# Graph network layer with normalised nodes, filtered edge messages and residual output

A Trainium2 kernel in Tile, and a series of changes to it. Each change is traced through the code, then its result is given.

Node rows are normalised, projected on TensorE and stored in DRAM as three BF16 parts, while `step` walks the edges in chunks of 512 and runs each stage for a chunk some steps ahead. Per chunk a filter network runs on TensorE and ScalarE through PSUM, neighbour rows are picked by a 0/1 matmul, and the VectorE product is scattered by GpSimd DMAs into the slot table of a segment. `Collect` loads those slots back, sums four blocks at a time into a PSUM tile `acc`, and `keep` moves or adds the sums into `kept["agg"]`. During the last segment the generators made by `finish` read the sums, apply the output network and store `out`; `go` resumes one of them by one stage. The accesses to each tile in the order of the code give the dependencies and the release of slots, and `flag` selects the slower `anyway` path when a bound was missed.

## The inputs

The reference program's inputs, by name, type and shape:

~~~text
x: float32 [12500, 128]
src: int32 [412500]
dst: int32 [412500]
edge_attr_20: float32 [412500, 20]
edge_weight: float32 [412500]
L0_gnn_W_in2f: float32 [128, 128]
L0_gnn_W_f1: float32 [20, 128]
L0_gnn_b_f1: float32 [128]
L0_gnn_W_f2: float32 [128, 128]
L0_gnn_b_f2: float32 [128]
L0_gnn_W_o1: float32 [128, 128]
L0_gnn_b_o1: float32 [128]
L0_gnn_W_o2: float32 [128, 128]
L0_gnn_b_o2: float32 [128]
~~~

## The kernel

This version passes the check below. Parts that the changes do not touch are left out, as marked.

~~~python
from contextlib import ExitStack
import concourse.bass as bass
import concourse.tile as tile
from concourse import mybir
from concourse.ap import dram_disjoint_views
from concourse.masks import make_identity
from concourse._compat import with_exitstack
F32 = mybir.dt.float32
BF16 = mybir.dt.bfloat16
F16 = mybir.dt.float16
I32 = mybir.dt.int32
AF = mybir.ActivationFunctionType
ALU = mybir.AluOpType
PSUM = bass.MemoryType.PSUM
P = 128
TG = 16
CH = 512
NCHUNK = TG * P // CH
QT = CH // P
SEGS = (68, 52, 30, 14, 14, 8, 8, 8)
RW = P + 1
VIEWS = 16
BG = 8
ZR = 8
ZN = 1
WR = 32
UT = 6
BIG = float(1 << 11)
EPS = 1e-5
FIRST = 64
NEAR = 2 * P
def ceil_div(a, b):
    return -(-a // b)
@with_exitstack
def gnn_kernel(
# ... lines 36 to 54 left out
):
    nc = tc.nc
    N, D = x.shape
    NG, _, RBF, _ = f_t.shape
    NT = NG * TG
    assert D == P and src_t.shape == (P, NT)
    NTILE = ceil_div(N, P)
    SUMT = ceil_div(N + P, P)
    parts = next(n for n in range(3, SUMT + 1) if SUMT % n == 0)
    const = ctx.enter_context(tc.tile_pool(name="const", bufs=1))
    NBLK = NTILE
    NFLAG = 6 * len(SEGS) + 9
    QB = QT * NBLK
    assert sum(SEGS) == NG
    NCH = ceil_div(n_edges, CH)
    class Segment:
        def __init__(self, k):
# ... lines 72 to 79 left out
            def low(m):
                return max(0, int(m - 5 * m ** 0.5)) // ZR * ZR
# ... lines 82 to 87 left out
            self.cleared = self.c0 + (self.c1 - self.c0) // 2 if k == 0 else self.c0
        def tiles(self, b):
            return self.T + (self.b0 <= b < self.b1)
        def row(self, b):
            return (b * self.T + min(max(b - self.b0, 0), self.b1 - self.b0)) * P
    def sbuf(name, shape, dtype=F32):
        return const.tile(shape, dtype, name=name)
    def spread(t, n):
        return t[:, None, :].to_broadcast([t.shape[0], n, P])
    QN = QT * P
    NQ = ceil_div(N, QN)
    NC = NG * NCHUNK
    NPART = ceil_div(NC, P)
    WP = 3 * WR
# ... lines 102 to 105 left out
    table_of = []
    for c in range(NC):
        n = c * CH * N // n_edges
        table_of.append(0 if n < QN - NEAR - P else min(n // QN, NQ - 1) + 1)
    ident = sbuf("ident", [P, P])
    eps = sbuf("eps", [P, 1])
    half = sbuf("half", [P, 1])
    win, wf1, wf2, wo1, wo2 = (sbuf(n, [P, P]) for n in ("win", "wf1", "wf2", "wo1", "wo2"))
    bf1, nbf1, bo1 = (sbuf(n, [P, 1]) for n in ("bf1", "nbf1", "bo1"))
    bf2, bo2 = (sbuf(n, [P, P]) for n in ("bf2", "bo2"))
    before = sbuf("before", [P, P])
    spare = sbuf("spare", [P, 1])
    prow = sbuf("prow", [WP, CH], BF16)
    ones = sbuf("ones", [P, 1])
    flag = sbuf("flag", [1, 1], I32)
    after = sbuf("after", [P, P], F16)
    rest_of = sbuf("rest_of", [P, P], F16)
    ones_b = sbuf("ones_b", [P, P], BF16)
    turn = sbuf("turn", [P, NCHUNK, QT])
    places = sbuf("places", [P, P])
    bf2_p = sbuf("bf2_p", [3, P], BF16)
    zero = sbuf("zero", [P, ZR * RW])
    bad = sbuf("bad", [1, NFLAG])
    none = sbuf("none", [P, 3 * P], BF16)
    h3 = tc.dram_tile([NTILE * P, 3 * P], BF16, name="h3")
    h3_t = [tc.dram_tile([r, 3 * P], BF16, name=f"h3_{i}") for i, (_, r) in enumerate(tables)]
    rel_d = tc.dram_tile([NC, CH], BF16, name="rel_d")
    sums = tc.dram_tile([SUMT * P, P], F32, name="sums")
    segs = [Segment(k) for k in range(len(SEGS))]
    ln = ctx.enter_context(tc.tile_pool(name="ln", bufs=2))
    state = ctx.enter_context(tc.tile_pool(name="state", bufs=1))
    early_room = state.tile([P, NTILE * P], F32, name="early_room", tag="agg")
    parts_c = [(c0, min(P, NC - c0)) for c0 in range(0, NC, P)]
    dc = [early_room[:, k * CH:(k + 1) * CH].bitcast(I32) for k in range(NPART)]
    rel = early_room[:, NPART * CH:NPART * CH * 3 // 2 + CH].bitcast(BF16)
# ... lines 141 to 144 left out
    def early_row(k):
        return early_room[0:1, rows_at + k * NC:rows_at + (k + 1) * NC]
    first = early_row(0).bitcast(I32)
    base, last_w, strays, kept_in = (early_row(k) for k in range(1, 5))
    def load_x(q):
        n = min(QT, NTILE - q * QT)
        full = min(n, N // P - q * QT)
        xb = ln.tile([P, QT, P], F32, name="xb")
        if full < n:
            nc.vector.memset(xb[:, full:n, :], 0.0)
            nc.sync.dma_start(xb[:N % P, full, :], x[q * QN + full * P:N, :])
        if full:
            nc.sync.dma_start(xb[:, :full, :], x[q * QN:q * QN + full * P, :]
                              .rearrange("(c p) f -> p c f", p=P))
        return xb
    def first_load(i):
        h = heads[i]
        nc.sync.dma_start(first[:, h], dst_c[h, 0:1].rearrange("c o -> o c"))
    def bounds(i):
        h = heads[i]
        c0 = h.start
        while c0 < h.stop:
            t = table_of[c0]
            c1 = next((c for c in range(c0, h.stop) if table_of[c] != t), h.stop)
            nc.gpsimd.memset(base[:, c0:c1], float(tables[t][0]))
            nc.gpsimd.memset(last_w[:, c0:c1], float(tables[t][1] - WR))
            c0 = c1
    def shift(i):
        h = heads[i]
        nc.vector.tensor_sub(strays[:, h], first[:, h], base[:, h])
        nc.vector.tensor_scalar(kept_in[:, h], strays[:, h], 0.0, None, op0=ALU.max)
        nc.vector.tensor_tensor(kept_in[:, h], kept_in[:, h], last_w[:, h], op=ALU.min)
        nc.vector.tensor_copy(shifts[i], kept_in[:, h])
        nc.vector.tensor_tensor(strays[:, h], strays[:, h], kept_in[:, h], op=ALU.not_equal)
        nc.vector.tensor_reduce(bad[:, NFLAG - 1 - i:NFLAG - i], strays[:, h],
                                axis=mybir.AxisListType.X, op=ALU.max)
    def part_load(k):
        c0, n = parts_c[k]
        nc.sync.dma_start(dc[k][:n, :], dst_c[c0:c0 + n, :])
    def relative(k):
        n = parts_c[k][1]
        d0 = ln.tile([P, 1], F32, name="d0")
        nc.vector.tensor_copy(d0[:n, :], dc[k][:n, 0:1])
        nc.vector.tensor_scalar(rel[:n, k, :], dc[k][:n, :], d0[:n, :], None, op0=ALU.subtract)
    def rel_store(k):
        c0, n = parts_c[k]
        nc.sync.dma_start(rel_d[c0:c0 + n, :], rel[:n, k, :])
    def ranges(psum):
        ends = ln.tile([P, 2, NPART], F32, name="ends", bufs=1)
# ... lines 194 to 200 left out
        worst = ln.tile([P, 1], F32, name="worst_rel", bufs=1)
        nc.vector.tensor_reduce(worst, ends, axis=mybir.AxisListType.XY, op=ALU.max)
        nbad = psum.tile([P, QT, P], F32, name="nbad", tag="acc")[:1, 0, :1]
        nc.tensor.matmul(nbad, worst, ones, start=True, stop=True)
        nc.vector.tensor_copy(bad[:, NFLAG - 3:NFLAG - 2], nbad)
    def constants():
        early[0] = load_x(0)
        part_load(0)
        first_load(0)
        nc.sync.dma_start(win, w_in2f)
        for j in range(NCHUNK):
            nc.sync.dma_start(wf1[32 * j:32 * j + RBF, :], w_f1)
        nc.scalar.preload_act_table_set("natural_log_exp_and_others")
        nc.scalar.dma_start(bf1, b_f1[:, None])
        nc.scalar.dma_start(wf2, w_f2)
        nc.scalar.dma_start(bf2, b_f2[None, :].to_broadcast([P, P]))
        make_identity(nc, ident)
        bounds(0)
        prow_i = early_room[:WP, rows_at + 5 * NC:rows_at + 5 * NC + CH].bitcast(I32)
        nc.gpsimd.iota(prow_i, pattern=[[0, CH]], base=0, channel_multiplier=43)
        nc.gpsimd.iota(places, pattern=[[1, P]], base=0, channel_multiplier=0,
                       allow_small_or_imprecise_dtypes=True)
        nc.gpsimd.memset(after, 1.0)
        nc.gpsimd.affine_select(out=after, in_=after, compare_op=ALU.is_ge, fill=0.0, base=-1,
                                pattern=[[1, P]], channel_multiplier=-1)
        nc.gpsimd.memset(zero, 0.0)
        nc.gpsimd.memset(before, 1.0)
        nc.gpsimd.affine_select(out=before, in_=before, compare_op=ALU.is_ge, fill=0.0, base=-1,
                                pattern=[[-1, P]], channel_multiplier=1)
        nc.gpsimd.iota(spare, pattern=[[1, 1]], base=N, channel_multiplier=1,
                       allow_small_or_imprecise_dtypes=True)
        bounds(1)
        nc.vector.memset(eps, EPS)
        nc.vector.memset(half, 0.5)
        nc.vector.memset(bad, 0.0)
        nc.vector.memset(rel[:, NPART - 1, :], 0.0)
        nc.vector.memset(ones, 1.0)
        nc.vector.memset(none, 0.0)
        nc.vector.memset(ones_b, 1.0)
        for t in range(QT):
            nc.vector.memset(turn[:, :, t:t + 1], -1.0 if t % 2 else 1.0)
        nc.vector.tensor_scalar(prow_i, prow_i, 7, None, op0=ALU.logical_shift_right)
        nc.vector.tensor_copy(prow, prow_i)
        nc.vector.scalar_tensor_tensor(after, ident, BIG, after, op0=ALU.mult, op1=ALU.add)
        nc.vector.tensor_scalar(rest_of, after, -1.0, 1.0, op0=ALU.mult, op1=ALU.add)
    def biases(psum):
        nc.vector.tensor_scalar(nbf1, bf1, -1.0, None, op0=ALU.mult)
        left = ln.tile([1, P], F32, name="bf2_left", bufs=1)
        b12 = psum.tile([P, QT, P], F32, name="b12", tag="acc")[0:1, 0, :]
        nc.tensor.matmul(b12, bf1, wf2, start=True, stop=True)
        nc.vector.tensor_add(left, b12, bf2[0:1, :])
        for k in range(3):
            part = ln.tile([1, P], BF16, name="bf2_part", bufs=3)
            nc.vector.tensor_copy(part, left)
            if k < 2:
                nc.vector.tensor_sub(left, left, part)
            nc.sync.dma_start(bf2_p[k:k + 1, :], part)
    def late_loads():
        nc.sync.dma_start(wo1, w_o1)
        nc.sync.dma_start(wo2, w_o2)
        nc.sync.dma_start(bo1, b_o1[:, None])
        nc.sync.dma_start(bo2, b_o2[None, :].to_broadcast([P, P]))
    early = {}
    def make_h(q, psum):
# ... lines 265 to 270 left out
        st = ln.tile([P, QT, 6], F32, name="st")
        mv = ln.tile([P, QT, 2], F32, name="mv")
# ... lines 273 to 275 left out
        rs = ln.tile([P, QT], F32, name="rs")
# ... lines 277 to 279 left out
        ve = ln.tile([P, QT], F32, name="ve")
        nc.vector.tensor_scalar(ve[:, :n], mv[:, :n, 1], EPS, -0.5, op0=ALU.add, op1=ALU.mult)
        r2 = ln.tile([P, QT], F32, name="r2")
# ... lines 283 to 290 left out
        xps = psum.tile([P, QT, P], F32, name="xps", tag="acc")
        for i in range(n):
            nc.tensor.transpose(xps[:, i, :], xb[:, i, :], ident)
        xT = ln.tile([P, QT, P], F32, name="xT")
        nc.scalar.activation(xT[:, :n, :], xps[:, :n, :], AF.Relu)
        yield
        hps = psum.tile([P, QT, P], F32, name="hps", tag="acc")
        for i in range(n):
            nc.tensor.matmul(hps[:, i, :], xT[:, i, :], win, start=True, stop=True)
        hb = ln.tile([P, QT, 3, P], BF16, name="hb")
        nc.scalar.activation(hb[:, :n, 0, :], hps[:, :n, :], AF.Copy)
        yield
        left = ln.tile([P, QT, P], F32, name="left")
# ... lines 304 to 307 left out
        for (b, rows), table in zip(tables, h3_t):
            lo = max(0, b - q * QN) // P
            hi = min(n, (b + rows - q * QN) // P)
            if lo < hi:
# ... lines 312 to 315 left out
                if b + rows == QN:
                    yield
            if q == NQ - 1:
                for r in range(NTILE * P - b, rows, P):
                    if r >= 0:
                        nc.sync.dma_start(table[r:r + P, :], none)
        nc.sync.dma_start(
            h3[q * QN:q * QN + n * P, :].rearrange("(c p) f -> p c f", p=P),
            hb[:, :n, :, :].rearrange("p c k f -> p c (k f)"))
        yield
    def softplus_parts(a, r, z, bias):
        nc.scalar.activation(a, z, AF.Abs, bias=bias)
        nc.scalar.activation(r, z, AF.Relu, bias=bias)
    def softplus_end(a, r):
        softplus_logs(a)
        nc.vector.tensor_add(r, r, a)
    def softplus_logs(a):
        nc.scalar.activation(a, a, AF.Exp, scale=-1.0)
        nc.scalar.activation(a, a, AF.Ln, bias=half, scale=0.5)
    def finish(t0, n, sT, quad, psum):
        n0 = t0 * P
        full = min(n, N // P - t0)
        rest = N - n0 - full * P if full < n else 0
        xo = quad.tile([P, QT, P], F32, name="xo", bufs=6)
        pieces = []
        if full:
            pieces.append((P, slice(0, full), slice(n0, n0 + full * P)))
        if rest:
            pieces.append((rest, slice(full, n), slice(n0 + full * P, N)))
        for p, cs, rows in pieces:
            nc.sync.dma_start(xo[:p, cs, :], x[rows, :].rearrange("(c p) f -> p c f", p=p))
        yield
        z = psum.tile([P, 2, CH], F32, name="z_out", tag="z")[:, 0, :n * P]
        nc.tensor.matmul(z, wo1, sT, start=True, stop=True)
        a_n = quad.tile([P, 2, CH], F32, name="a_out", tag="a", bufs=2)[:, 0, :n * P]
        r_n = quad.tile([P, 2, CH], F32, name="r_out", tag="r", bufs=3)[:, 0, :n * P]
        softplus_parts(a_n, r_n, z, bo1)
        softplus_logs(a_n)
        yield
        nc.vector.tensor_add(r_n, r_n, a_n)
        for p, cs, rows in pieces:
            xi = xo[:p, cs, :]
            nc.vector.tensor_add(xi, xi, spread(bo2[:p, :], xi.shape[1]))
        yield
        v = psum.tile([P, QT, P], F32, name="v_out", tag="v", bufs=3)
        for i in range(n):
            nc.tensor.matmul(v[:, i, :], r_n[:, i * P:(i + 1) * P], wo2, start=True, stop=True)
        yield
        for p, cs, rows in pieces:
            xi = xo[:p, cs, :]
            nc.vector.tensor_add(xi, xi, v[:p, cs, :])
        yield
        for p, cs, rows in pieces:
            nc.sync.dma_start(out[rows, :].rearrange("(c p) f -> p c f", p=p), xo[:p, cs, :])
    def anyway(edge, quad, psum):
        none = edge.tile([P, SUMT // parts * P], F32, name="none", bufs=1)
        nc.vector.memset(none, 0.0)
        rows = sums[:, :].rearrange("(p a c) f -> a p (c f)", p=P, a=parts)
        for a in range(parts):
            nc.sync.dma_start(rows[a], none)
        with tc.For_i(0, NG, 1) as g:
            f = edge.tile([P, CH], F32, name="f")
            for j in range(NCHUNK):
                nc.sync.dma_start(f[32 * j:32 * j + RBF, :],
                                  f_t[bass.ds(g, 1), j].rearrange("b k n -> k (b n)"))
            ends = []
            for name, t in (("src", src_t), ("dst", dst_t)):
                e = edge.tile([P, TG], I32, name=name)
                nc.sync.dma_start(e, t[:, bass.ds(g * TG, TG)])
                ends.append(e)
            rcut = edge.tile([P, TG], F32, name="rcut")
            nc.sync.dma_start(rcut, rcut_t[:, bass.ds(g * TG, TG)])
            src = edge.tile([P, TG], F32, name="src_f")
            nc.vector.tensor_copy(src, ends[0])
            a = edge.tile([P, NCHUNK, CH], F32, name="a")
            r = edge.tile([P, NCHUNK, CH], F32, name="r")
            for c in range(NCHUNK):
                z = psum.tile([P, 2, CH], F32, name="z")[:, 0, :]
# ... lines 394 to 397 left out
            count = edge.tile([P, TG], F32, name="count")
            other = edge.tile([P, TG], F32, name="other")
            row = edge.tile([P, TG], I32, name="row")
            for t in range(TG):
                c, i = divmod(t, QT)
                nodes = psum.tile([P, P], F32, name="nodes")
                nc.tensor.transpose(nodes, src[:, t:t + 1].to_broadcast([P, P]), ident)
                same = quad.tile([P, P], F32, name="same")
                nc.vector.tensor_scalar(same, nodes, src[:, t:t + 1], rcut[:, t:t + 1],
                                        op0=ALU.is_equal, op1=ALU.mult)
                mark = quad.tile([P, P], F32, name="mark")
# ... lines 409 to 417 left out
                near = quad.tile([P, 3, P], BF16, name="near")
# ... lines 419 to 421 left out
                v = psum.tile([P, P], F32, name="v", bufs=3)
                nc.tensor.matmul(v, r[:, c, i * P:(i + 1) * P], wf2, start=True, stop=True)
                hg = quad.tile([P, P], F32, name="hg")
                nc.vector.tensor_add(hg, near[:, 1, :], near[:, 2, :])
                nc.vector.tensor_add(hg, hg, near[:, 0, :])
                m = quad.tile([P, P], F32, name="m")
                nc.vector.tensor_add(m, v, bf2)
                nc.vector.tensor_mul(m, m, hg)
                acc = psum.tile([P, P], F32, name="acc")
                nc.tensor.matmul(acc, same, m, start=True, stop=True)
                o = quad.tile([P, P], F32, name="o")
                nc.scalar.activation(o, acc, AF.Copy)
                nc.gpsimd.indirect_dma_start(
                    out=sums[:, :], out_offset=bass.IndirectOffsetOnAxis(ap=row[:, one], axis=0),
                    in_=o, in_offset=None, compute_op=ALU.add)
        for t0 in range(0, NTILE, QT):
            n = min(QT, NTILE - t0)
            o = quad.tile([P, QT, P], F32, name="s_out")
            nc.sync.dma_start(o[:, :n, :], sums[t0 * P:(t0 + n) * P, :].rearrange("(c p) f -> p c f", p=P))
            tps = psum.tile([P, QT, P], F32, name="t_out", tag="nodes")
            for i in range(n):
                nc.tensor.transpose(tps[:, i, :], o[:, i, :], ident)
            sT = quad.tile([P, QT, P], F32, name="sT")
            nc.scalar.activation(sT[:, :n, :], tps[:, :n, :], AF.Copy)
            for _ in finish(t0, n, sT[:, :n, :].rearrange("p c f -> p (c f)"), quad, psum):
                pass
    with tc.tile_pool(name="edge", bufs=2) as edge, tc.tile_pool(
        name="quad", bufs=3
    ) as quad, tc.tile_pool(name="psum", bufs=1, space=PSUM) as psum, tc.tile_pool(name="state_ps", bufs=1, space=PSUM) as state_ps:
        NB = 2
        SB = 8
        kept = {}
        free = state_ps.tile([P, CH], F32, name="free")[:, :QB]
        free_v = free.rearrange("p (t b) -> p t b", b=NBLK)
        count_ps = state_ps.tile([P, P], F32, name="count_ps")
        def clear(seg):
            todo = []
            def put(b, e, low):
                half = seg.tiles(b) * P // 2
                v = seg.views[VIEWS][seg.row(b):seg.row(e), :].rearrange(
                    "(r c) f -> r (c f)", c=half)
                for q in range(0, 2 * (e - b), P):
                    n = min(P, 2 * (e - b) - q)
                    for r in range(low, half - low, ZN * ZR):
                        w = min(ZN * ZR, half - low - r)
                        todo.append((
                            v[q:q + n, r * RW:(r + w) * RW].rearrange("r (k f) -> r k f", f=ZR * RW),
                            zero[:n, None, :].to_broadcast([n, w // ZR, ZR * RW])))
            full = (NBLK - 1) // BG * BG
            for b, e in ((0, seg.b0), (seg.b0, min(seg.b1, full)), (seg.b1, full)):
                if b < e:
                    put(b, e, seg.low)
            for b in range(full, NBLK):
                low = seg.low if b < NBLK - 1 else seg.low_last
                half = seg.tiles(b) * P // 2
                n = (half - 2 * low) // ZR
                for r in range(2):
                    r0 = seg.row(b) + r * half + low
                    todo.append((seg.views[VIEWS][r0:r0 + n * ZR, :]
                                 .rearrange("(q c) f -> q (c f)", c=ZR), zero[:n, :]))
            return todo
        class Group:
            def __init__(self, g):
# ... lines 485 to 487 left out
                if g % NB == 0:
                    f = edge.tile([P, NB, CH], F32, name="f")
# ... lines 490 to 495 left out
                if i % SB == 0:
                    w = min(SB, ceil_div(self.seg.c1, NCHUNK) - g) * TG
                    cols = slice(g * TG, g * TG + w)
                    src_i = edge.tile([P, SB * TG], I32, name="src_i")
                    nc.sync.dma_start(src_i[:, :w], src_t[:, cols])
                    rcut = edge.tile([P, SB * TG], F32, name="rcut")
# ... lines 502 to 507 left out
                self.rel = edge.tile([WP, NCHUNK, CH], BF16, name="rel", bufs=4)
# ... lines 509 to 513 left out
            def rows(self, c):
                k = self.g * NCHUNK + c
                t = table_of[k]
                i = int(k >= FIRST)
                at = k - heads[i].start
                self.near[c] = edge.tile([WP, P], BF16, name="near", bufs=8)
                start = nc.sync.value_load(shifts[i][0:1, at:at + 1], min_val=0,
                                           max_val=tables[t][1] - WR)
                nc.sync.dma_start(self.near[c], h3_t[t][bass.ds(start, WR), :]
                                  .rearrange("r (k f) -> (r k) f", f=P))
            def columns(self):
                if len(self.cols) == 3:
                    w, src_i, _ = self.cols
                    part = edge.tile([P, SB * TG], I32, name="part")
                    nc.vector.tensor_scalar(part[:, :w], src_i[:, :w], 7, None,
                                            op0=ALU.logical_shift_right)
                    blk = edge.tile([P, SB * TG], F32, name="blk")
# ... lines 531 to 533 left out
                    place = edge.tile([P, SB * TG], F32, name="place")
                    nc.vector.tensor_copy(place[:, :w], src_i[:, :w])
                    seg = self.seg
                    row = edge.tile([P, 2, SB * TG], F32, name="row_of")
# ... lines 538 to 546 left out
                    start = edge.tile([P, SB * TG], F32, name="start")
# ... lines 548 to 558 left out
            def hidden(self, c):
                z = psum.tile([P, 2, CH], F32, name="z")
                for k in range(2):
                    rows = slice(32 * (c + k), 32 * (c + k) + RBF)
                    nc.tensor.matmul(z[:, k, :], wf1[rows, :], self.f[rows, :],
                                     start=True, stop=True)
                a = quad.tile([P, 2, CH], F32, name="a", bufs=2)
                nc.scalar.activation(a, z, AF.Abs, bias=bf1)
                nc.scalar.activation(a, a, AF.Exp, scale=-1.0)
                self.pair[c] = z, a
            def hidden_log(self, c):
                _, a = self.pair[c]
                nc.scalar.activation(a, a, AF.Ln, bias=half, scale=0.5)
            def hidden_end(self, c):
                z, a = self.pair[c]
                r = quad.tile([P, 2, CH], F32, name="r")
                nc.vector.scalar_tensor_tensor(r, z, nbf1, a, op0=ALU.max, op1=ALU.add)
                self.pair[c] = r
            def blocks(self, c):
                inb = quad.tile([P, QT, NBLK], F16, name="inb")
                nc.vector.tensor_tensor(
                    inb, count_ps[:, None, :NBLK].to_broadcast([P, QT, NBLK]),
                    self.blk[:, c * QT:(c + 1) * QT, None].to_broadcast([P, QT, NBLK]),
                    op=ALU.is_equal)
                self.inb[c] = inb.rearrange("p t b -> p (t b)")
            def rank(self, c):
                seg = self.seg
                if c == 0:
                    self.top = edge.tile([P, TG], F32, name="top")
                    self.slot = edge.tile([P, TG], I32, name="slot", bufs=4)
# ... lines 589 to 624 left out
            def pass_on(self):
                nc.tensor.matmul(free, rest_of, kept["inb"], start=False, stop=False,
                                 skip_group_check=True)
            def used(self):
                used = state.tile([1, QT, NBLK], F32, name="used")
                nc.vector.tensor_copy(used.rearrange("p t b -> p (t b)"), free[0:1, :])
                return used
            def limit(self, k, op, bound, used):
                ext = state.tile([1, 1], F32, name="ext")
                nc.vector.tensor_reduce(ext, used, axis=mybir.AxisListType.XY,
                                        op=ALU.max if op == ALU.is_gt else ALU.min)
                nc.vector.tensor_scalar(bad[:, k:k + 1], ext, float(bound), None, op0=op)
            def window(self, c):
                at = quad.tile([WP, CH], BF16, name="at")
                nc.vector.tensor_tensor(at, self.rel[:, c, :], prow, op=ALU.is_equal)
                self.pick = at
            def picked(self, c, at):
                ps = psum.tile([P, QT, P], F32, name="picked", tag="v", bufs=3)
                near = self.near.pop(c)
                for i in range(QT):
                    nc.tensor.matmul(ps[:, i, :], at[:, i * P:(i + 1) * P], near,
                                     start=True, stop=True)
                hg = quad.tile([P, QT, P], F32, name="hg", bufs=2)
                for i in range(QT):
                    j = c * QT + i
                    nc.scalar.activation(hg[:, i, :], ps[:, i, :], AF.Copy,
                                         scale=self.rcut[:, j:j + 1])
                return hg
            def value(self, c):
                v = psum.tile([P, QT, P], F32, name="v", bufs=3)
                nc.tensor.matmul(v.rearrange("p t f -> p (t f)"), ones_b[:3, :], spread(bf2_p, QT),
                                 start=True, stop=False, skip_group_check=True)
                r = self.pair[c // 2 * 2][:, c % 2, :]
                for i in range(QT):
                    nc.tensor.matmul(v[:, i, :], r[:, i * P:(i + 1) * P], wf2,
                                     start=False, stop=True, skip_group_check=True)
                return v
            def message(self, c, v, hg):
                if c % 2 == 0:
                    kept["o"] = quad.tile([P, 2 * QT, RW], F32, name="o", bufs=4)
                    w = min(2, self.n - c) * QT
                    nc.vector.tensor_copy(kept["o"][:, :w, P], self.place[:, c * QT:c * QT + w])
                o = kept["o"][:, c % 2 * QT:(c % 2 + 1) * QT, :]
                nc.vector.tensor_mul(o[:, :, :P], v, hg)
                views = self.seg.views
                for i in range(QT):
                    j = c * QT + i
                    put = nc.gpsimd.indirect_dma_start(
                        out=views[j % VIEWS],
                        out_offset=bass.IndirectOffsetOnAxis(ap=self.slot[:, j:j + 1], axis=0),
                        in_=o[:, i, :],
                        in_offset=None,
                    )
                    if i == 0 and self.g * NCHUNK + c == self.seg.cleared:
                        for name in self.seg.clears:
                            tc.add_manual_dep(
                                put.ins, name,
                                mybir.DependencyInfo(mybir.DependencyClass.Sync,
                                                     mybir.DependencyReason.DATA),
                                reason="cleared slots")
        class Collect:
            def __init__(self, seg):
# ... lines 687 to 689 left out
                while b < NBLK:
                    T = seg.tiles(b)
# ... lines 692 to 698 left out
            def load(self, u):
                if u >= len(self.units):
                    return
                b, nb, t0, nt = self.units[u]
                T, r = self.seg.tiles(b), self.seg.row(b)
                m = edge.tile([P, UT, RW], F32, name="m", bufs=5)
                nc.sync.dma_start(
                    m[:, :nb * nt, :].rearrange("p (b t) f -> p b (t f)", b=nb),
                    self.seg.table[r:r + nb * T * P, :]
                    .rearrange("(b p t) f -> p b t f", p=P, t=T)[:, :, t0:t0 + nt, :]
                    .rearrange("p b t f -> p b (t f)"))
                self.m[u] = m
            def compare(self, u):
                _, nb, _, nt = self.units[u]
                n = nb * nt
                to = edge.tile([P, UT, P], F32, name="to", bufs=3)
                nc.vector.tensor_tensor(to[:, :n, :], count_ps[:, None, :].to_broadcast([P, n, P]),
                                        self.m[u][:, :n, P:].to_broadcast([P, n, P]),
                                        op=ALU.is_equal)
                self.to[u] = to
            def add(self, u):
                b0, nb, t0, nt = self.units[u]
                m, to = self.m.pop(u), self.to.pop(u)
                for j in range(nb * nt):
                    b, t = b0 + j // nt, t0 + j % nt
                    i = b % QT
                    if i == 0 and t == 0:
                        self.acc[b // QT] = psum.tile([P, QT, P], F32, name="acc")
                    nc.tensor.matmul(self.acc[b // QT][:, i, :], m[:, j, :P], to[:, j, :],
                                     start=t == 0, stop=t == self.seg.tiles(b) - 1)
                    if t == self.seg.tiles(b) - 1 and (i == QT - 1 or b == NBLK - 1):
                        self.done.append(b)
                        owed.append(self)
            def ends(self, u):
                b0, nb, t0, nt = self.units[u]
                b = b0 + nb - 1
                return t0 + nt == self.seg.tiles(b) and (b % QT == QT - 1 or b == NBLK - 1)
            def keep(self):
                for b in self.done:
                    b0 = b // QT * QT
                    acc = self.acc.pop(b // QT)
                    if "agg" not in kept:
                        kept["agg"] = state.tile([P, NBLK, P], F32, name="agg")
                    sums_b = kept["agg"][:, b0:b + 1, :]
                    if self.seg is segs[0]:
                        nc.scalar.activation(sums_b, acc[:, :b + 1 - b0, :], AF.Copy)
                    else:
                        nc.vector.tensor_add(sums_b, sums_b, acc[:, :b + 1 - b0, :])
                    self.kept.append((b0, b + 1 - b0, sums_b.rearrange("p c f -> p (c f)")))
                self.done = []
        groups = {}
        LG, LW, LR, LZ = 12, 6, 6, 4
        def of(k):
            return groups[k // NCHUNK], k % NCHUNK
        hgs, ats, vs = {}, {}, {}
        summed = []
        owed = []
        def step(k, units=()):
            def has(j):
                return 0 <= j < NCH
            j = k + LG
            if has(j) and j % NCHUNK == 0:
                groups[j // NCHUNK] = Group(j // NCHUNK)
            if has(k + LW):
                g, c = of(k + LW)
                g.rows(c)
            for c, u in units:
                c.load(u + AHEAD)
            j = k + LR + 1
            if has(j):
                g, c = of(j)
                if c == 0:
                    g.columns()
                g.blocks(c)
            j = k + LZ - 2
            if has(j) and j % 2 == 0:
                g, c = of(j)
                g.hidden_end(c)
            if has(k + 2):
                g, c = of(k + 2)
                g.window(c)
                ats[k + 2] = g.pick
            if has(k):
                g, c = of(k)
                g.message(c, vs.pop(k), hgs.pop(k))
            for c in owed:
                c.keep()
            owed.clear()
            if has(k + 1):
                g, c = of(k + 1)
                vs[k + 1] = g.value(c)
            if has(k + 1):
                g, c = of(k + 1)
                hgs[k + 1] = g.picked(c, ats.pop(k + 1))
            for c, u in units:
                c.compare(u)
            j = k + LR
            if has(j):
                g, c = of(j)
                g.rank(c)
            j = k + LZ
            if has(j) and j % 2 == 0:
                g, c = of(j)
                g.hidden(c)
            j = k + LZ - 1
            if has(j) and j % 2 == 0:
                g, c = of(j)
                g.hidden_log(c)
            for c, u in units:
                if summed:
                    summed[0].add(summed[1])
                summed[:] = c, u
            j = k + LR
            if has(j):
                g, c = of(j)
                g.rank_end(c)
# ... lines 815 to 817 left out
        AHEAD = 3
# ... lines 819 to 822 left out
        while i < len(segs):
            j = max(range(i, len(segs)), key=lambda j: sum(todo[i:j + 1]) / (due[j] - t0))
            n = sum(todo[i:j + 1])
            for m in range(n):
                zeros.setdefault(t0 + m * (due[j] - t0) // n, []).append(clears.pop(0))
            t0, i = due[j], j + 1
        at = [seg.c1 + 9 for seg in segs[:-1]]
        work = [sum(seg.tiles(b) for b in range(NBLK)) for seg in segs[:-1]]
        end = NCH + 6
        rate = {}
        while len(rate) < len(at):
            n = len(at) - len(rate)
            j = max(range(n), key=lambda j: sum(work[j:n]) / (end - at[j]))
            for i in range(j, n):
                rate[i] = sum(work[j:n]) / (end - at[j])
            end = at[j]
        pos = 0.0
        todo = []
        for i, c in enumerate(collects[:-1]):
            for u, (_, nb, _, nt) in enumerate(c.units):
                pos = max(pos, at[i])
                todo.append((int(pos), c, u))
                pos += nb * nt / rate[i]
        i, k = 0, todo[0][0]
        units[k] = [todo[0][1:]]
        while i < len(todo):
            k += 1
            while i < len(todo) and todo[i][0] < k:
                if i + 1 < len(todo):
                    units.setdefault(k, []).append(todo[i + 1][1:])
                else:
                    units.setdefault(k, [])
                i += 1
                if todo[i - 1][1].ends(todo[i - 1][2]):
                    break
        def rest():
            first_load(1)
            part_load(1)
            late_loads()
            for _ in range(3):
                yield
            shift(1)
            for k in range(1, NPART):
                relative(k)
                if k + 1 < NPART:
                    part_load(k + 1)
                yield
                yield
                rel_store(k)
                for _ in range(4):
                    yield
            yield from ranges(psum)
        def side():
            h = []
            for i in range(1000):
                if i % 9 == 0 and 2 + i // 9 < NQ:
                    h.append(make_h(2 + i // 9, psum))
                if i == 5:
                    h.append(rest())
                for m in list(h):
                    if next(m, 1):
                        h.remove(m)
                if not h and i > 5:
                    return
                yield
        with tc.manual_schedule():
            constants()
            nc.scalar.activation(count_ps, places, AF.Copy)
            h = [make_h(q, psum) for q in range(2)]
            next(h[0])
            relative(0)
            shift(0)
            next(h[0])
            next(h[0])
            aside = side()
            start = {-9: (1, 0), -7: (2, 0), -6: (0, 1), -5: (1, 1)}
            start |= {k: (0, 1) for k in range(-4, 1)}
            for k in range(-LG, max(NCH, max(units) + 1)):
                for seg, d in zeros.get(k, ()):
                    seg.clears.append(nc.sync.dma_start(*d).ins.name)
                now = units.get(k, ())
                for c, u in now:
# ... lines 905 to 910 left out
                for m, n in zip(h, start.get(k, (0, 0))):
                    for _ in range(n):
                        next(m, None)
                if k == -6:
                    biases(psum)
                if k >= 0:
                    next(aside, None)
            summed[0].add(summed[1])
            summed[0].keep()
            worst = state.tile([1, 1], F32, name="worst")
            nc.vector.tensor_reduce(worst, bad, axis=mybir.AxisListType.X, op=ALU.max)
            nc.vector.tensor_copy(flag, worst)
            last = collects[-1]
            outs = []
            for b in range(0, NBLK, QT):
                n = min(QT, NBLK - b)
                sT = kept["agg"][:, b:b + n, :].rearrange("p c f -> p (c f)")
                outs.append(finish(b, n, sT, quad, psum))
            def go(q):
                if 0 <= q < NQ:
                    next(outs[q], None)
            go(0)
            for u in range(AHEAD):
                last.load(u)
            last.compare(0)
            q = 0
            for u in range(len(last.units)):
                last.load(u + AHEAD)
                if u + 1 < len(last.units):
                    last.compare(u + 1)
                if last.kept:
                    last.kept = []
                    go(q - 4)
                last.add(u)
                if last.done:
                    last.keep()
                    go(q + 1)
                    go(q - 1)
                    go(q - 2)
                    go(q - 3)
                    go(q - 4)
                    q += 1
            for q in range(NQ, NQ + 5):
                go(q - 4)
                go(q - 1)
                go(q - 2)
                go(q - 3)
                go(q - 4)
    missed = nc.values_load(flag[0:1, 0:1], min_val=0, max_val=P)
    with tc.If(missed > 0):
        with tc.tile_pool(name="any_e", bufs=2) as edge, tc.tile_pool(
            name="any_q", bufs=2
        ) as quad, tc.tile_pool(name="any_ps", bufs=1, space=PSUM) as psum:
            anyway(edge, quad, psum)
_WEIGHTS = ["W_in2f", "W_f1", "b_f1", "W_f2", "b_f2", "W_o1", "b_o1", "W_o2", "b_o2"]
def kernel(**inputs):
# ... lines 967 to 973 left out
    pad = -n_edges % size
    def padded(a, spread=0):
        more = np.arange(pad, dtype=a.dtype) * spread % x.shape[0]
        return np.concatenate([np.asarray(a), more.astype(a.dtype)])
    def by_partition(a):
        return np.ascontiguousarray(a.reshape(-1, P).T)
# ... lines 980 to 993 left out
    args = [
        nc.dram_tensor(f"in_{k}", a.shape, mybir.dt.from_np(a.dtype), kind="ExternalInput").ap()
        for k, a in arrays.items()
    ]
    args.append(nc.dram_tensor("out_0", x.shape, F32, kind="ExternalOutput").ap())
# ... lines 999 to 1003 left out
~~~

## The check

Each version is built for the chip and then run in the instruction-level simulator with its race detector on. The run must end, and the outputs must be finite and agree with the reference within bounds. A version can fail by a data race (a PSUM bank conflict among them), a semaphore race, a deadlock, NaN or inf, wrong values, a read of memory that it has not written, or a refusal by the build. The simulator fills memory that was never written with NaN and refuses most reads of bytes that still belong to an earlier tile. Tile gives a tile its slot at its first write; tiles of one tag take their slots in the order in which the code first writes them, while other ready work may be reordered; a deadlock over slots is found when the kernel is built.

## Change 1, to the kernel above

~~~diff
--- before.py
+++ after.py
@@ -345,6 +345,10 @@
         for p, cs, rows in pieces:
             nc.sync.dma_start(xo[:p, cs, :], x[rows, :].rearrange("(c p) f -> p c f", p=p))
         yield
+        for p, cs, rows in pieces:
+            xi = xo[:p, cs, :]
+            nc.vector.tensor_add(xi, xi, spread(bo2[:p, :], xi.shape[1]))
+        yield
         z = psum.tile([P, 2, CH], F32, name="z_out", tag="z")[:, 0, :n * P]
         nc.tensor.matmul(z, wo1, sT, start=True, stop=True)
         a_n = quad.tile([P, 2, CH], F32, name="a_out", tag="a", bufs=2)[:, 0, :n * P]
@@ -353,9 +357,6 @@
         softplus_logs(a_n)
         yield
         nc.vector.tensor_add(r_n, r_n, a_n)
-        for p, cs, rows in pieces:
-            xi = xo[:p, cs, :]
-            nc.vector.tensor_add(xi, xi, spread(bo2[:p, :], xi.shape[1]))
         yield
         v = psum.tile([P, QT, P], F32, name="v_out", tag="v", bufs=3)
         for i in range(n):
@@ -364,9 +365,7 @@
         for p, cs, rows in pieces:
             xi = xo[:p, cs, :]
             nc.vector.tensor_add(xi, xi, v[:p, cs, :])
-        yield
-        for p, cs, rows in pieces:
-            nc.sync.dma_start(out[rows, :].rearrange("(c p) f -> p c f", p=p), xo[:p, cs, :])
+            nc.sync.dma_start(out[rows, :].rearrange("(c p) f -> p c f", p=p), xi)
     def anyway(edge, quad, psum):
         none = edge.tile([P, SUMT // parts * P], F32, name="none", bufs=1)
         nc.vector.memset(none, 0.0)
@@ -728,7 +727,6 @@
                                      start=t == 0, stop=t == self.seg.tiles(b) - 1)
                     if t == self.seg.tiles(b) - 1 and (i == QT - 1 or b == NBLK - 1):
                         self.done.append(b)
-                        owed.append(self)
             def ends(self, u):
                 b0, nb, t0, nt = self.units[u]
                 b = b0 + nb - 1
@@ -752,7 +750,6 @@
             return groups[k // NCHUNK], k % NCHUNK
         hgs, ats, vs = {}, {}, {}
         summed = []
-        owed = []
         def step(k, units=()):
             def has(j):
                 return 0 <= j < NCH
@@ -781,9 +778,8 @@
             if has(k):
                 g, c = of(k)
                 g.message(c, vs.pop(k), hgs.pop(k))
-            for c in owed:
-                c.keep()
-            owed.clear()
+            if summed:
+                summed[0].keep()
             if has(k + 1):
                 g, c = of(k + 1)
                 vs[k + 1] = g.value(c)
@@ -930,8 +926,10 @@
                 if 0 <= q < NQ:
                     next(outs[q], None)
             go(0)
+            go(1)
             for u in range(AHEAD):
                 last.load(u)
+            go(0)
             last.compare(0)
             q = 0
             for u in range(len(last.units)):
@@ -944,18 +942,17 @@
                 last.add(u)
                 if last.done:
                     last.keep()
+                    go(q + 2)
                     go(q + 1)
                     go(q - 1)
                     go(q - 2)
                     go(q - 3)
-                    go(q - 4)
                     q += 1
             for q in range(NQ, NQ + 5):
                 go(q - 4)
                 go(q - 1)
                 go(q - 2)
                 go(q - 3)
-                go(q - 4)
     missed = nc.values_load(flag[0:1, 0:1], min_val=0, max_val=P)
     with tc.If(missed > 0):
         with tc.tile_pool(name="any_e", bufs=2) as edge, tc.tile_pool(
~~~

This change moves the bo2 addition in finish to its own earlier stage, joins the out store to the last addition, reorders the go calls, and replaces the owed list with a keep call on summed[0] in each step. Two things are to be checked: whether every Collect with entries in done gets its keep call, and whether each generator in outs is resumed through its out store.

`add` records a finished block only in `self.done` now. In `step`, `summed[0].keep()` stands before the loop that runs `summed[0].add(summed[1])` and then sets `summed[:] = c, u`. `todo` lists all units of one Collect before those of the next. The last unit of `collects[0]` is therefore added when unit 0 of `collects[1]` arrives: `NBLK - 1` enters `done`, and `summed` at once names `collects[1]`. Every later step keeps only the Collect in `summed`, so that entry stays in `done`, and the `AF.Copy` that first writes the last blocks of `agg` is never issued.

After the loop, `summed[0].keep()` serves the last of `collects[:-1]`. Its segment is not `segs[0]`, so `nc.vector.tensor_add(sums_b, sums_b, acc[:, :b + 1 - b0, :])` reads blocks of `agg` that nothing has written. A chip would add onto whatever bytes that part of the slot held.

The generators have six stages and get six resumes each, the sixth from `go(q - 4)`, so the stores are reached. The fault is the lost keep.

Verdict: it reads memory that it has not written, or goes out of bounds.

Result: the version read memory that it had not written, or went out of bounds.

~~~text
RuntimeError: Attempt to read data for sbuf tensor agg_18285 (id: 2271) accessed memory that's uninitialized
~~~

## Change 2, to the kernel above

~~~diff
--- before.py
+++ after.py
@@ -345,6 +345,10 @@
         for p, cs, rows in pieces:
             nc.sync.dma_start(xo[:p, cs, :], x[rows, :].rearrange("(c p) f -> p c f", p=p))
         yield
+        for p, cs, rows in pieces:
+            xi = xo[:p, cs, :]
+            nc.vector.tensor_add(xi, xi, spread(bo2[:p, :], xi.shape[1]))
+        yield
         z = psum.tile([P, 2, CH], F32, name="z_out", tag="z")[:, 0, :n * P]
         nc.tensor.matmul(z, wo1, sT, start=True, stop=True)
         a_n = quad.tile([P, 2, CH], F32, name="a_out", tag="a", bufs=2)[:, 0, :n * P]
@@ -353,9 +357,6 @@
         softplus_logs(a_n)
         yield
         nc.vector.tensor_add(r_n, r_n, a_n)
-        for p, cs, rows in pieces:
-            xi = xo[:p, cs, :]
-            nc.vector.tensor_add(xi, xi, spread(bo2[:p, :], xi.shape[1]))
         yield
         v = psum.tile([P, QT, P], F32, name="v_out", tag="v", bufs=3)
         for i in range(n):
@@ -364,9 +365,7 @@
         for p, cs, rows in pieces:
             xi = xo[:p, cs, :]
             nc.vector.tensor_add(xi, xi, v[:p, cs, :])
-        yield
-        for p, cs, rows in pieces:
-            nc.sync.dma_start(out[rows, :].rearrange("(c p) f -> p c f", p=p), xo[:p, cs, :])
+            nc.sync.dma_start(out[rows, :].rearrange("(c p) f -> p c f", p=p), xi)
     def anyway(edge, quad, psum):
         none = edge.tile([P, SUMT // parts * P], F32, name="none", bufs=1)
         nc.vector.memset(none, 0.0)
@@ -930,8 +929,10 @@
                 if 0 <= q < NQ:
                     next(outs[q], None)
             go(0)
+            go(1)
             for u in range(AHEAD):
                 last.load(u)
+            go(0)
             last.compare(0)
             q = 0
             for u in range(len(last.units)):
@@ -944,18 +945,17 @@
                 last.add(u)
                 if last.done:
                     last.keep()
+                    go(q + 2)
                     go(q + 1)
                     go(q - 1)
                     go(q - 2)
                     go(q - 3)
-                    go(q - 4)
                     q += 1
             for q in range(NQ, NQ + 5):
                 go(q - 4)
                 go(q - 1)
                 go(q - 2)
                 go(q - 3)
-                go(q - 4)
     missed = nc.values_load(flag[0:1, 0:1], min_val=0, max_val=P)
     with tc.If(missed > 0):
         with tc.tile_pool(name="any_e", bufs=2) as edge, tc.tile_pool(
~~~

This change moves the bo2 addition in finish to its own earlier stage, joins the out store to the last addition, and starts the generators earlier through a new order of go calls. Two things are to be checked: whether the z matmul of each generator follows the last.keep() that completes its part of kept["agg"], and whether the six xo slots cover all generators between load and store.

Call round q the pass in which `last.done` is true; its `last.keep()` completes quad q of `kept["agg"]`. The z matmul is the third stage of `finish`. Generator j from 2 on gets its resumes from `go(q + 2)` in round j-2, `go(q + 1)` in round j-1 and `go(q - 1)` in round j+1. Generator 0 takes its first two from the two `go(0)` calls, generator 1 from `go(1)` and round 0. The third resume thus always falls one round after the keep of quad j, and for the last generator in the closing loop.

Rounds j+2 and j+3 give the fourth and fifth resumes, and `go(q - 4)` the sixth, which holds the store.

The load of generator q+2 in round q follows the store of generator q-4, issued under `if last.kept:` by the start of that pass. Generators q-3 to q+2 hold `xo` then: six tiles for `bufs=6`. The store stands ahead of the load on `nc.sync`, so the wait for a slot ends.

Verdict: it passes the check.

Result: the version passed the check.

## Change 3, to the kernel above

~~~diff
--- before.py
+++ after.py
@@ -336,7 +336,7 @@
         n0 = t0 * P
         full = min(n, N // P - t0)
         rest = N - n0 - full * P if full < n else 0
-        xo = quad.tile([P, QT, P], F32, name="xo", bufs=6)
+        xo = quad.tile([P, QT, P], F32, name="xo")
         pieces = []
         if full:
             pieces.append((P, slice(0, full), slice(n0, n0 + full * P)))
~~~

This change drops bufs=6 from the xo tile in finish, so xo takes the default number of slots of the quad pool. Two things are to be checked: whether that number covers all finish generators that stand between their x load and their out store, and whether each xo load is issued after the store that frees its slot.

The pool is opened with `name="quad", bufs=3`, so tag `xo` has three slots. Call round q the pass in which `last.done` is true. `go(0)` before the loop loads generator 0, and `go(q + 1)` loads generators 1, 2 and 3 in rounds 0, 1 and 2. The store is the sixth stage. Generator 0 is resumed in rounds 1, 2 and 3, then by `go(q - 4)` under `if last.kept:`, and reaches its store with the `go(q - 4)` of round 4. When generator 3 loads in round 2, generators 0, 1 and 2 hold all three slots, and none has stored. Six tiles overlap here, against three slots.

The load of generator j is written in round j-1, and the store of generator j-3 only in round j+1. Both are `nc.sync` DMAs under `with tc.manual_schedule():`. The load of generator 3 waits for a slot; the slot of generator 0 is released by its store; that store stands behind the waiting load on the same queue. The circle is closed, and no `xo` slot comes free.

Verdict: it deadlocks.

Result: the version deadlocked.

~~~text
DeadlockException: Deadlock detected!
Tile xo_54867 (needed by I-54868, InstDMACopy from kernel.py::346) is waiting for a slot of tag 'xo' (without tag= or offset=, a tile's tag is its name) of pool 'quad' (bufs=3); all of that tag's slots are held by xo_54791, xo_54819, xo_54839.
If the tiles on a line above must be live at the same time, raise bufs= for their tag or give some of them another tag.
  line 999, in kernel: with tile.TileContext(nc) as tc:
~~~

## Change 4, on top of change 2

~~~diff
--- before.py
+++ after.py
@@ -345,10 +345,6 @@
         for p, cs, rows in pieces:
             nc.sync.dma_start(xo[:p, cs, :], x[rows, :].rearrange("(c p) f -> p c f", p=p))
         yield
-        for p, cs, rows in pieces:
-            xi = xo[:p, cs, :]
-            nc.vector.tensor_add(xi, xi, spread(bo2[:p, :], xi.shape[1]))
-        yield
         z = psum.tile([P, 2, CH], F32, name="z_out", tag="z")[:, 0, :n * P]
         nc.tensor.matmul(z, wo1, sT, start=True, stop=True)
         a_n = quad.tile([P, 2, CH], F32, name="a_out", tag="a", bufs=2)[:, 0, :n * P]
@@ -357,6 +353,9 @@
         softplus_logs(a_n)
         yield
         nc.vector.tensor_add(r_n, r_n, a_n)
+        for p, cs, rows in pieces:
+            xi = xo[:p, cs, :]
+            nc.vector.tensor_add(xi, xi, spread(bo2[:p, :], xi.shape[1]))
         yield
         v = psum.tile([P, QT, P], F32, name="v_out", tag="v", bufs=3)
         for i in range(n):
@@ -945,7 +944,6 @@
                 last.add(u)
                 if last.done:
                     last.keep()
-                    go(q + 2)
                     go(q + 1)
                     go(q - 1)
                     go(q - 2)
@@ -956,6 +954,7 @@
                 go(q - 1)
                 go(q - 2)
                 go(q - 3)
+                go(q - 4)
     missed = nc.values_load(flag[0:1, 0:1], min_val=0, max_val=P)
     with tc.If(missed > 0):
         with tc.tile_pool(name="any_e", bufs=2) as edge, tc.tile_pool(
~~~

This change moves the bo2 addition back beside the a_n addition with one yield fewer, removes go(q + 2), and adds a second go(q - 4) to the closing loop. Two things are to be checked: whether the z matmul of every generator, those resumed before the loop included, follows the last.keep() for its part of kept["agg"], and whether every generator reaches its out store.

Five stages remain: the load, z, the `r_n` sum with bo2, the v matmuls, and the last addition with the store. Call round q the pass whose `last.keep()` completes quad q. Generator j from 2 on loads by `go(q + 1)` in round j-1 and runs z by `go(q - 1)` in round j+1, after the keep of quad j. The calls before the loop break this for two generators. The two `go(0)` calls give generator 0 its load and its z before any unit of `last` is added. `go(1)` loads generator 1, and `go(q + 1)` of round 0 runs its z one round before quad 1 is kept. Both read the sums of `segs[:-1]` only, without the 8 groups of the last segment.

Every generator reaches the store: from 2 on the fifth resume is `go(q - 4)`, and generators 0 and 1 store at `go(q - 3)`. The extra `go(q - 4)` in the closing loop finds its generator finished.

Rows 0 to 1023 of `out` are therefore computed from incomplete sums; the later write by `keep` cannot reach them.

Verdict: it gives wrong values.

Result: the version gave wrong values.

~~~text
output 0 (12500, 128): relative error 2.936e-02 (under 2e-2 is asked for); farthest at (1000, 87): -2.8496992588043213 for -4.470492362976074
~~~
